# A change to a kernel

A Trainium2 kernel in Tile for eight cores. Each change is traced through the code before it is run; then its result is given, and at the end why.

## The inputs

From the reference program:

~~~python
kernel_name = 'mk_flamingo_gated_d1_seqx_r4_896e5e'
~~~

The reference program's inputs, by name, type and shape, before any split over the cores:

~~~text
x: bfloat16 [32, 256, 256]
ctx_1024: bfloat16 [32, 256, 256]
g_xattn: bfloat16 [1]
g_ffn: bfloat16 [1]
L0_xattn_Wq: bfloat16 [256, 256]
L0_xattn_bq: bfloat16 [256]
L0_xattn_Wk: bfloat16 [256, 256]
L0_xattn_bk: bfloat16 [256]
L0_xattn_Wv: bfloat16 [256, 256]
L0_xattn_bv: bfloat16 [256]
L0_xattn_Wo: bfloat16 [256, 256]
L0_xattn_bo: bfloat16 [256]
L0_ffn_w_gate: bfloat16 [768, 256]
L0_ffn_w_up: bfloat16 [768, 256]
L0_ffn_w_down: bfloat16 [256, 768]
~~~

## The kernel

This version passes the check below.

~~~python
import numpy as np
import ml_dtypes
import concourse.bass as bass
from concourse import mybir
F32 = mybir.dt.float32
BF = mybir.dt.bfloat16
I16 = mybir.dt.int16
U16 = mybir.dt.uint16
I8 = mybir.dt.int8
ALU = mybir.AluOpType
ACTF = mybir.ActivationFunctionType
AX = mybir.AxisListType
G8 = [list(range(8))]
W = 178
QMAX = 32767.0
def input_shard_spec():
    c = ("core_a", "core_b", "hbm")
    return {"x": (c, None, None), "ctx_1024": (c, None, None)}
def _consts():
    bf = ml_dtypes.bfloat16
    p = np.arange(128)
    ident = np.eye(128)
    perm = np.zeros((128, 128))
    perm[p, p ^ 8] = 1.0
    inv = 1.0 / 10000.0 ** (np.arange(0, 16, 2) / 16.0)
    f = np.arange(256)[:, None] * inv[None, :]
    emb = np.concatenate([f, f], -1)
    cos, sin = np.cos(emb).T, np.sin(emb).T
    sin = sin * np.where(np.arange(16) < 8, -1.0, 1.0)[:, None]
    cos, sin = np.tile(cos, (8, 1)), np.tile(sin, (8, 1))
    j = np.arange(W)
    m0 = (np.abs(p[:, None] - j[None]) <= 50)
    m1 = (np.abs(p[:, None] + 50 - j[None]) <= 50)
    ones = np.zeros((128, 2, 32))
    ones[:, 0, :16] = 1
    ones[:, 1, 16:] = 1
    big = np.concatenate([ident, perm, cos, sin, m0, m1, ones.reshape(128, 64)], 1).astype(bf)
    me = ((p // 16) % 2 == 0)
    f32 = np.concatenate([ident, np.stack([me, ~me], 1)], 1).astype(np.float32)
    return np.ascontiguousarray(big), np.ascontiguousarray(f32)
def kernel(tc, ins, outs):
    nc = tc.nc
    V, S, P, T = nc.vector, nc.scalar, nc.gpsimd, nc.tensor
    out = outs[0]
    big_np, f32_np = _consts()
    cb_d = nc.inline_tensor(big_np, name="cbig")
    cf_d = nc.inline_tensor(f32_np, name="cf32")
    NB = big_np.shape[1]
    with tc.sbuf_pool(name="c", bufs=1) as cp, tc.sbuf_pool(name="w", bufs=3) as wp, tc.psum_pool(name="ps", bufs=1) as pp:
        n = [0]
        def bigps(dt=F32, cols=1024):
            n[0] += 1
            return pp.tile([128, cols], dt, name=f"b{n[0]}", tag="big", bufs=3)
        def sps(shape, dt=F32):
            n[0] += 1
            return pp.tile(shape, dt, name=f"s{n[0]}", tag="g", bufs=2)
        g2 = cp.tile([128, 2], BF, name="g2")
        xt = cp.tile([128, 8, 256], BF, name="xt")
        ct = cp.tile([128, 8, 256], BF, name="ct", tag="L2")
        wn = cp.tile([128, 4, 2, 256], BF, name="wn")
        cb = cp.tile([128, NB], BF, name="cb")
        cf = cp.tile([128, 130], F32, name="cf")
        b4 = cp.tile([4, 128], BF, name="b4")
        bvo = cp.tile([128, 2, 256], BF, name="bvo")
        nc.sync.dma_start(out=cb[:], in_=cb_d[:, :])
        nc.sync.dma_start(out=ct[:], in_=ins["ctx_1024"].rearrange("b (h p) f -> p (b h) f", p=128))
        for i, k in enumerate(("Wk", "Wq", "Wv", "Wo")):
            nc.scalar.dma_start(out=wn[:, i], in_=ins["L0_xattn_" + k].rearrange("(c p) f -> p c f", p=128))
        nc.sync.dma_start(out=xt[:], in_=ins["x"].rearrange("b (h p) f -> p (b h) f", p=128))
        nc.sync.dma_start(out=cf[:], in_=cf_d[:, :])
        nc.scalar.dma_start(out=b4[0:2, :], in_=ins["L0_xattn_bk"].rearrange("(c p) -> c p", p=128))
        nc.scalar.dma_start(out=b4[2:4, :], in_=ins["L0_xattn_bq"].rearrange("(c p) -> c p", p=128))
        for i, k in enumerate(("bv", "bo")):
            nc.gpsimd.dma_start(out=bvo[:, i], in_=ins["L0_xattn_" + k][:].partition_broadcast(128))
        for i, k in enumerate(("g_xattn", "g_ffn")):
            nc.gpsimd.dma_start(out=g2[:, i : i + 1], in_=ins[k][:].partition_broadcast(128))
        wff = cp.tile([128, 3, 1536], BF, name="wff", tag="L1")
        for i, k in enumerate(("w_gate", "w_up")):
            nc.gpsimd.dma_start(out=wff[:, i].rearrange("p (c f) -> p c f", f=256), in_=ins["L0_ffn_" + k].rearrange("(c p) f -> p c f", p=128))
        nc.gpsimd.dma_start(out=wff[:, 2].rearrange("p (c f) -> p c f", f=768), in_=ins["L0_ffn_w_down"].rearrange("(c p) f -> p c f", p=128))
        ident, perm = cb[:, 0:128], cb[:, 128:256]
        cosT, sinT = cb[:, 256:512], cb[:, 512:768]
        mask = cb[:, 768 : 768 + 2 * W]
        ones2 = cb[:, 768 + 2 * W : 768 + 2 * W + 64].rearrange("p (a b) -> p a b", a=2)
        identf, me = cf[:, 0:128], cf[:, 128:130]
        th = cp.tile([128, 2], F32, name="th")
        S.activation(th[:], g2[:], ACTF.Tanh)
        S.preload_act_table_set("natural_log_exp_and_others")
        onesf = cp.tile([1, 128], F32, name="onesf")
        V.memset(onesf[:], 1.0)
        sblk = cp.tile([128, 3, 48], F32, name="sblk")
        sinv = cp.tile([128, 3, 48], F32, name="sinv")
        wq8 = cp.tile([128, 3, 48, 32], I8, name="wq8")
        wdq = cp.tile([128, 3, 48, 32], BF, name="wdq")
        for i in range(3):
            w3 = wff[:, i].rearrange("p (b k) -> p b k", k=32)
            V.tensor_reduce(out=sblk[:, i], in_=w3, axis=AX.X, op=ALU.max, apply_absolute_value=True)
            V.tensor_scalar(out=sblk[:, i], in0=sblk[:, i], scalar1=1.0 / 7.0, scalar2=1e-12, op0=ALU.mult, op1=ALU.max)
            V.reciprocal(sinv[:, i], sblk[:, i])
            V.tensor_tensor(out=wq8[:, i], in0=w3, in1=sinv[:, i].unsqueeze(2).to_broadcast([128, 48, 32]), op=ALU.mult)
            V.tensor_tensor(out=wdq[:, i], in0=wq8[:, i], in1=sblk[:, i].unsqueeze(2).to_broadcast([128, 48, 32]), op=ALU.mult)
        wgT = cp.tile([128, 2, 2, 768], BF, name="wgT")
        wdT = cp.tile([128, 6, 256], BF, name="wdT")
        for i in range(2):
            wv = wdq[:, i].rearrange("p b k -> p (b k)")
            for kc in range(2):
                ps = sps([128, 768], BF)
                for c in range(6):
                    T.transpose(ps[:, c * 128 : c * 128 + 128], wv[:, c * 256 + kc * 128 : c * 256 + kc * 128 + 128], ident)
                S.copy(wgT[:, i, kc], ps[:])
        wv = wdq[:, 2].rearrange("p b k -> p (b k)")
        for c0 in range(0, 6, 3):
            ps = sps([128, 768], BF)
            for c in range(3):
                for oc in range(2):
                    T.transpose(ps[:, c * 256 + oc * 128 : c * 256 + oc * 128 + 128], wv[:, oc * 768 + (c0 + c) * 128 : oc * 768 + (c0 + c) * 128 + 128], ident)
            S.copy(wdT[:, c0 : c0 + 3].rearrange("p c f -> p (c f)"), ps[:])
        wT = cp.tile([128, 4, 2, 2, 256], BF, name="wT")
        for i in range(4):
            nv = 2 if i < 2 else 1
            ps = sps([128, nv * 512], BF)
            for v in range(nv):
                for kc in range(2):
                    for oc in range(2):
                        o = v * 512 + kc * 256 + oc * 128
                        T.transpose(ps[:, o : o + 128], wn[:, i, oc, kc * 128 : kc * 128 + 128], perm if v else ident)
            V.tensor_copy(wT[:, i, 0:nv].rearrange("p v k f -> p (v k f)"), ps[:])
        bps = sps([128, 4], BF)
        T.transpose(bps[:], b4[:], ident[0:4, 0:4])
        bcol = cp.tile([128, 4], BF, name="bcol")
        V.tensor_copy(bcol[:], bps[:])
        bps2 = sps([128, 8])
        T.matmul(bps2[:, 0:4], lhsT=ident, rhs=bcol[:], start=True, stop=True)
        T.matmul(bps2[:, 4:8], lhsT=perm, rhs=bcol[:], start=True, stop=True)
        bias = cp.tile([128, 2, 4], F32, name="bias")
        V.tensor_copy(bias[:].rearrange("p a b -> p (a b)"), bps2[:])
        def layernorm(src, dst):
            st = cp.tile([128, 8, 6], F32, name=f"st{n[0]}")
            mv = cp.tile([128, 8, 2], F32, name=f"mv{n[0]}")
            rs = cp.tile([128, 8], F32, name=f"rs{n[0]}")
            for t in range(8):
                V.bn_stats(st[:, t], src[:, t])
                V.bn_aggr(mv[:, t], st[:, t])
            V.tensor_scalar_add(rs[:], mv[:, :, 1], 1e-5)
            S.activation(rs[:], rs[:], ACTF.Ln)
            S.activation(rs[:], rs[:], ACTF.Exp, scale=-0.5)
            for t in range(8):
                V.tensor_scalar(out=dst[:, t], in0=src[:, t], scalar1=mv[:, t, 0:1], scalar2=rs[:, t : t + 1], op0=ALU.subtract, op1=ALU.mult)
        xn = cp.tile([128, 8, 256], BF, name="xn", tag="L3")
        layernorm(xt, xn)
        def transpose_all(src, dst):
            for kc in range(2):
                ps = bigps(BF, 1024)
                for t in range(8):
                    T.transpose(ps[:, t * 128 : t * 128 + 128], src[:, t, kc * 128 : kc * 128 + 128], ident)
                dst(kc, ps)
        cT = cp.tile([128, 2, 1024], BF, name="cT", tag="L4")
        xT = cp.tile([128, 2, 1024], BF, name="xT")
        transpose_all(ct, lambda kc, ps: S.copy(cT[:, kc], ps[:]))
        transpose_all(xn, lambda kc, ps: S.copy(xT[:, kc], ps[:]))
        kT = cp.tile([128, 2, 1024], BF, name="kT")
        kE = cp.tile([128, 2, 2, 1024], BF, name="kE")
        qT = cp.tile([128, 2, 1024], BF, name="qT")
        for i, (src, dst) in enumerate(((cT, kT), (xT, qT))):
            for blk in range(2):
                for h in range(2):
                    ps = bigps()
                    for v in range(2):
                        for kc in range(2):
                            T.matmul(ps[:, v * 512 : v * 512 + 512], lhsT=wT[:, i, v, kc, blk * 128 : blk * 128 + 128], rhs=src[:, kc, h * 512 : h * 512 + 512], start=kc == 0, stop=kc == 1)
                    t1 = wp.tile([128, 512], BF, name="t1")
                    t2 = wp.tile([128, 512], BF, name="t2")
                    for v, (t_, tab) in enumerate(((t1, cosT), (t2, sinT))):
                        V.scalar_tensor_tensor(out=t_[:].rearrange("p (a b) -> p a b", a=2), in0=ps[:, v * 512 : v * 512 + 512].rearrange("p (a b) -> p a b", a=2), scalar=bias[:, v, i * 2 + blk : i * 2 + blk + 1], in1=tab.unsqueeze(1).to_broadcast([128, 2, 256]), op0=ALU.add, op1=ALU.mult)
                    d = dst[:, blk, h * 512 : h * 512 + 512]
                    V.tensor_add(d, t1[:], t2[:])
                    if i == 0:
                        for par in range(2):
                            P.tensor_scalar(out=kE[:, par, blk, h * 512 : h * 512 + 512], in0=d, scalar1=me[:, par : par + 1], scalar2=None, op0=ALU.mult)
        vp = cp.tile([128, 8, 8, 2, 32], BF, name="vp")
        P.memset(vp[:], 0.0)
        for t0 in range(0, 8, 2):
            ps = sps([128, 2, 256])
            for t in range(2):
                for kc in range(2):
                    T.matmul(ps[:, t], lhsT=cT[:, kc, (t0 + t) * 128 : (t0 + t) * 128 + 128], rhs=wT[:, 2, 0, kc], start=kc == 0, stop=kc == 1)
            for t in range(2):
                p4 = ps[:, t].rearrange("p (a b d) -> p a b d", b=2, d=16)
                b4v = bvo[:, 0].rearrange("p (a b d) -> p a b d", b=2, d=16)
                for par in range(2):
                    V.tensor_add(vp[:, t0 + t, :, par, par * 16 : par * 16 + 16], p4[:, :, par], b4v[:, :, par])
        oT = cp.tile([128, 2, 1024], BF, name="oT")
        for b in range(4):
            for blk in range(2):
                pex = {}
                for par in range(2):
                    tiles = [bigps(), bigps()]
                    for kt in range(2):
                        for rg in range(4):
                            o = (rg % 2) * 512 + kt * W
                            T.matmul(
                                tiles[rg // 2][:, o : o + W],
                                lhsT=kE[32 * rg : 32 * rg + 32, par, blk, b * 256 + kt * 128 : b * 256 + kt * 128 + 128],
                                rhs=qT[32 * rg : 32 * rg + 32, blk, b * 256 + kt * 78 : b * 256 + kt * 78 + W],
                                start=True, stop=True,
                            )
                    for rp in range(2):
                        e = wp.tile([128, 2, 2 * W], BF, name="e", bufs=6)
                        S.activation(e[:], tiles[rp][:].rearrange("p (a b) -> p a b", a=2)[:, :, 0 : 2 * W], ACTF.Exp, scale=0.25)
                        V.tensor_tensor(out=e[:], in0=e[:], in1=mask.unsqueeze(1).to_broadcast([128, 2, 2 * W]), op=ALU.mult)
                        pex[par, rp] = e
                pv = sps([128, 512])
                for par in range(2):
                    for kt in range(2):
                        for vd in range(2):
                            for rg in range(4):
                                T.matmul(
                                    pv[32 * rg : 32 * rg + 32, vd * 256 + kt * 78 : vd * 256 + kt * 78 + W],
                                    lhsT=ones2[:, par] if vd else vp[:, b * 2 + kt, blk * 4 + rg, par],
                                    rhs=pex[par, rg // 2][:, rg % 2, kt * W : kt * W + W],
                                    start=(par == 0 and kt == 0 and vd == 0),
                                    stop=(par == 1 and kt == 1 and vd == 1),
                                    skip_group_check=True,
                                    tile_position=(0, 32 * rg),
                                )
                ln = wp.tile([128, 256], F32, name="ln")
                S.activation(ln[:], pv[:, 256:512], ACTF.Ln)
                S.activation(ln[:], ln[:], ACTF.Exp, scale=-1.0)
                V.tensor_tensor(out=oT[:, blk, b * 256 : b * 256 + 256], in0=pv[:, 0:256], in1=ln[:], op=ALU.mult)
        xb = cp.tile([128, 8, 256], F32, name="xb")
        tbo = cp.tile([128, 256], F32, name="tbo")
        V.tensor_scalar(out=tbo[:], in0=bvo[:, 1], scalar1=th[:, 0:1], scalar2=None, op0=ALU.mult)
        P.tensor_tensor(out=xb[:], in0=xt[:], in1=tbo[:].unsqueeze(1).to_broadcast([128, 8, 256]), op=ALU.add)
        x1 = cp.tile([128, 8, 256], F32, name="x1")
        for t in range(0, 8, 2):
            ps = sps([128, 2, 256])
            for u in range(2):
                for blk in range(2):
                    T.matmul(ps[:, u], lhsT=oT[:, blk, (t + u) * 128 : (t + u) * 128 + 128], rhs=wT[:, 3, 0, blk], start=blk == 0, stop=blk == 1)
            V.scalar_tensor_tensor(out=x1[:, t : t + 2], in0=ps[:], scalar=th[:, 0:1], in1=xb[:, t : t + 2], op0=ALU.mult, op1=ALU.add)
        xn2 = cp.tile([128, 8, 256], BF, name="xn2")
        layernorm(x1, xn2)
        def gmax(loc, k):
            nm = f"gm{n[0]}"
            n[0] += 1
            ev = cp.tile([128, 8, k], F32, name=nm + "e")
            lm = cp.tile([128, k], F32, name=nm + "l")
            with tc.collective(replica_groups=G8, shared_outs=[ev[:]], sems=1) as cc:
                (recv,) = cc.sems
                inc = cc.remote_dma_broadcast_einops(ev[:], loc[:], remote_sem=recv, repeat="R p f -> S p R f")
                cc.wait_inc(recv, inc, acquire=[ev[:]])
            V.tensor_reduce(out=lm[:], in_=ev[:].rearrange("p r k -> p k r"), axis=AX.X, op=ALU.max)
            row = cp.tile([1, k], F32, name=nm + "r")
            ps = sps([1, k, 128])
            for i in range(k):
                T.transpose(ps[:, i], lm[:, i : i + 1], identf)
            V.tensor_reduce(out=row[:], in_=ps[:], axis=AX.X, op=ALU.max)
            ps2 = sps([128, k])
            T.matmul(ps2[:], lhsT=onesf[:], rhs=row[:], start=True, stop=True)
            g = cp.tile([128, k], F32, name=nm + "g")
            V.tensor_copy(g[:], ps2[:])
            return g
        sc = lambda nm: cp.tile([128, 1], F32, name=nm)
        def ts(o, i, s1, s2, op0, op1):
            V.tensor_scalar(out=o[:], in0=i, scalar1=s1, scalar2=s2, op0=op0, op1=op1)
        l1 = cp.tile([128, 1], F32, name="l1")
        V.tensor_reduce(out=l1[:], in_=xn2[:].rearrange("p a b -> p (a b)"), axis=AX.X, op=ALU.max, apply_absolute_value=True)
        gx = gmax(l1, 1)
        sx, isx = sc("sx"), sc("isx")
        ts(sx, gx[:], 1.0 / QMAX, 1e-12, ALU.mult, ALU.max)
        V.reciprocal(isx[:], sx[:])
        xi = cp.tile([128, 2, 1024], I16, name="xi", tag="L2")
        xq = cp.tile([128, 2, 1024], BF, name="xq", tag="L4")
        def xquant(kc, ps):
            V.tensor_scalar(out=xi[:, kc], in0=ps[:], scalar1=isx[:], scalar2=None, op0=ALU.mult)
            V.tensor_copy(xq[:, kc], xi[:, kc])
        transpose_all(xn2, xquant)
        gb = cp.tile([128, 2, 6, 1024], BF, name="gb", tag="L5")
        st2 = cp.tile([128, 2, 6], F32, name="st2")
        for c in range(6):
            for i in range(2):
                ps = bigps()
                for kc in range(2):
                    for h in range(2):
                        T.matmul(ps[:, h * 512 : h * 512 + 512], lhsT=wgT[:, i, kc, c * 128 : c * 128 + 128], rhs=xq[:, kc, h * 512 : h * 512 + 512], start=kc == 0, stop=kc == 1)
                S.copy(gb[:, i, c], ps[:])
                V.tensor_reduce(out=st2[:, i, c : c + 1], in_=ps[:], axis=AX.X, op=ALU.max, apply_absolute_value=True)
        l2 = cp.tile([128, 2], F32, name="l2")
        V.tensor_reduce(out=l2[:], in_=st2[:], axis=AX.X, op=ALU.max)
        ggu = gmax(l2, 2)
        sgu = cp.tile([128, 2], F32, name="sgu")
        isgu = cp.tile([128, 2], F32, name="isgu")
        cgu = cp.tile([128, 2], F32, name="cgu")
        V.tensor_scalar(out=sgu[:], in0=ggu[:], scalar1=sx[:], scalar2=1.0 / QMAX, op0=ALU.mult, op1=ALU.mult)
        V.tensor_scalar(out=sgu[:], in0=sgu[:], scalar1=1e-12, scalar2=None, op0=ALU.max)
        V.reciprocal(isgu[:], sgu[:])
        V.tensor_scalar(out=cgu[:], in0=isgu[:], scalar1=sx[:], scalar2=None, op0=ALU.mult)
        hsg = sc("hsg")
        ts(hsg, sgu[:, 0:1], 0.5, None, ALU.mult, ALU.bypass)
        gq = gb[:, 0].bitcast(I16)
        uq = gb[:, 1].bitcast(I16)
        hb = cp.tile([128, 6, 1024], BF, name="hb")
        st3 = cp.tile([128, 6], F32, name="st3")
        for c in range(6):
            V.tensor_scalar(out=gq[:, c], in0=gb[:, 0, c], scalar1=cgu[:, 0:1], scalar2=None, op0=ALU.mult)
            tt = wp.tile([128, 1024], F32, name="tt")
            S.activation(tt[:], gq[:, c], ACTF.Tanh, scale=hsg[:])
            sq = wp.tile([128, 1024], U16, name="sq", bufs=2)
            P.tensor_scalar(out=sq[:], in0=tt[:], scalar1=32768.0, scalar2=32768.0, op0=ALU.mult, op1=ALU.add)
            V.tensor_tensor(out=hb[:, c], in0=gq[:, c], in1=sq[:], op=ALU.mult)
            V.tensor_reduce(out=st3[:, c : c + 1], in_=hb[:, c], axis=AX.X, op=ALU.max, apply_absolute_value=True)
            V.tensor_scalar(out=uq[:, c], in0=gb[:, 1, c], scalar1=cgu[:, 1:2], scalar2=None, op0=ALU.mult)
        l3 = sc("l3")
        V.tensor_reduce(out=l3[:], in_=st3[:], axis=AX.X, op=ALU.max)
        gh = gmax(l3, 1)
        fh, sh, ish, ch = sc("fh"), sc("sh"), sc("ish"), sc("ch")
        ts(fh, sgu[:, 0:1], 1.0 / 65536.0, None, ALU.mult, ALU.bypass)
        V.tensor_scalar(out=sh[:], in0=gh[:], scalar1=fh[:], scalar2=1.0 / QMAX, op0=ALU.mult, op1=ALU.mult)
        ts(sh, sh[:], 1e-12, None, ALU.max, ALU.bypass)
        V.reciprocal(ish[:], sh[:])
        V.tensor_tensor(out=ch[:], in0=fh[:], in1=ish[:], op=ALU.mult)
        pb = hb
        st4 = cp.tile([128, 6], F32, name="st4")
        for c in range(6):
            hq = wp.tile([128, 1024], I16, name="hq", bufs=2)
            V.tensor_scalar(out=hq[:], in0=hb[:, c], scalar1=ch[:], scalar2=None, op0=ALU.mult)
            V.tensor_tensor(out=pb[:, c], in0=hq[:], in1=uq[:, c], op=ALU.mult)
            V.tensor_reduce(out=st4[:, c : c + 1], in_=pb[:, c], axis=AX.X, op=ALU.max, apply_absolute_value=True)
        l4 = sc("l4")
        V.tensor_reduce(out=l4[:], in_=st4[:], axis=AX.X, op=ALU.max)
        gp = gmax(l4, 1)
        fp, so, iso, co, to = sc("fp"), sc("so"), sc("iso"), sc("co"), sc("to")
        V.tensor_tensor(out=fp[:], in0=sh[:], in1=sgu[:, 1:2], op=ALU.mult)
        V.tensor_scalar(out=so[:], in0=gp[:], scalar1=fp[:], scalar2=1.0 / QMAX, op0=ALU.mult, op1=ALU.mult)
        ts(so, so[:], 1e-12, None, ALU.max, ALU.bypass)
        V.reciprocal(iso[:], so[:])
        V.tensor_tensor(out=co[:], in0=fp[:], in1=iso[:], op=ALU.mult)
        V.tensor_tensor(out=to[:], in0=so[:], in1=th[:, 1:2], op=ALU.mult)
        oi = hb[:].bitcast(I16)
        oq = cp.tile([128, 6, 1024], BF, name="oq", tag="L1")
        for h in range(2):
            hs = slice(h * 512, h * 512 + 512)
            for c in range(6):
                V.tensor_scalar(out=oi[:, c, hs], in0=pb[:, c, hs], scalar1=co[:], scalar2=None, op0=ALU.mult)
                S.copy(oq[:, c, hs], oi[:, c, hs])
        res = cp.tile([128, 8, 256], BF, name="res", tag="L3")
        every = cp.tile([128, 8, 8, 256], BF, name="every", tag="L5")
        for t in range(0, 8, 2):
            ps = sps([128, 2, 256])
            for u in range(2):
                for c in range(6):
                    T.matmul(ps[:, u], lhsT=oq[:, c, (t + u) * 128 : (t + u) * 128 + 128], rhs=wdT[:, c], start=c == 0, stop=c == 5)
            V.scalar_tensor_tensor(out=res[:, t : t + 2], in0=ps[:], scalar=to[:], in1=x1[:, t : t + 2], op0=ALU.mult, op1=ALU.add)
            ev = every[:, :, t : t + 2, :]
            with tc.collective(replica_groups=G8, shared_outs=[ev], sems=1) as cc:
                (recv,) = cc.sems
                inc = cc.remote_dma_broadcast_einops(ev, res[:, t : t + 2], remote_sem=recv, repeat="R p t f -> S p R t f")
                cc.wait_inc(recv, inc, acquire=[ev])
            for r in range(8):
                nc.sync.dma_start(out=out[r * 4 + t // 2].rearrange("(h p) f -> p h f", p=128), in_=every[:, r, t : t + 2, :])
~~~

## The check

Each version is built for the chip and then run in the instruction-level simulator with its race detector on. The run must end, and the outputs must be finite and agree with the reference within bounds. A version can fail by a data race, a semaphore race, a deadlock, NaN or inf, wrong values, a read of memory that it has not written, or a refusal by the build. The simulator fills memory that was never written with NaN and refuses most reads of bytes that still belong to an earlier tile. Tile gives a tile its slot at its first write; tiles of one tag take their slots in the order in which the code first writes them, while other ready work may be reordered; a deadlock over slots is found when the kernel is built.

## Change 1, to the kernel above

~~~diff
--- before.py
+++ after.py
@@ -15,7 +15,7 @@
 QMAX = 32767.0
 def input_shard_spec():
     c = ("core_a", "core_b", "hbm")
-    return {"x": (c, None, None), "ctx_1024": (c, None, None)}
+    return {"x": (c, None, None), "ctx_1024": (c, None, None), "L0_ffn_w_gate": (c, None), "L0_ffn_w_up": (c, None), "L0_ffn_w_down": (None, c)}
 def _consts():
     bf = ml_dtypes.bfloat16
     p = np.arange(128)
@@ -31,10 +31,11 @@
     j = np.arange(W)
     m0 = (np.abs(p[:, None] - j[None]) <= 50)
     m1 = (np.abs(p[:, None] + 50 - j[None]) <= 50)
+    mneg = np.where(np.concatenate([m0, m1], 1), 0.0, -240000.0)
     ones = np.zeros((128, 2, 32))
     ones[:, 0, :16] = 1
     ones[:, 1, 16:] = 1
-    big = np.concatenate([ident, perm, cos, sin, m0, m1, ones.reshape(128, 64)], 1).astype(bf)
+    big = np.concatenate([ident, perm, cos, sin, mneg, ones.reshape(128, 64)], 1).astype(bf)
     me = ((p // 16) % 2 == 0)
     f32 = np.concatenate([ident, np.stack([me, ~me], 1)], 1).astype(np.float32)
     return np.ascontiguousarray(big), np.ascontiguousarray(f32)
@@ -54,69 +55,55 @@
         def sps(shape, dt=F32):
             n[0] += 1
             return pp.tile(shape, dt, name=f"s{n[0]}", tag="g", bufs=2)
+        table = [None]
+        def act(o, i, f, **kw):
+            r = S.activation(o, i, f, **kw)
+            tc.add_manual_dep(r.ins, table[0].ins.name, mybir.DependencyInfo(mybir.DependencyClass.NoSync, mybir.DependencyReason.DATA), reason="act table")
+            return r
         g2 = cp.tile([128, 2], BF, name="g2")
         xt = cp.tile([128, 8, 256], BF, name="xt")
         ct = cp.tile([128, 8, 256], BF, name="ct", tag="L2")
         wn = cp.tile([128, 4, 2, 256], BF, name="wn")
         cb = cp.tile([128, NB], BF, name="cb")
         cf = cp.tile([128, 130], F32, name="cf")
-        b4 = cp.tile([4, 128], BF, name="b4")
-        bvo = cp.tile([128, 2, 256], BF, name="bvo")
+        b6 = cp.tile([6, 128], BF, name="b6")
+        bo = cp.tile([128, 256], BF, name="bo")
+        wff = cp.tile([128, 704], BF, name="wff")
+        def lw(i, k):
+            nc.scalar.dma_start(out=wn[:, i], in_=ins["L0_xattn_" + k].rearrange("(c p) f -> p c f", p=128))
+        def lx(dst, k, h):
+            nc.sync.dma_start(out=dst[:, 4 * h : 4 * h + 4], in_=ins[k][2 * h : 2 * h + 2].rearrange("b (h p) f -> p (b h) f", p=128))
         nc.sync.dma_start(out=cb[:], in_=cb_d[:, :])
-        nc.sync.dma_start(out=ct[:], in_=ins["ctx_1024"].rearrange("b (h p) f -> p (b h) f", p=128))
-        for i, k in enumerate(("Wk", "Wq", "Wv", "Wo")):
-            nc.scalar.dma_start(out=wn[:, i], in_=ins["L0_xattn_" + k].rearrange("(c p) f -> p c f", p=128))
-        nc.sync.dma_start(out=xt[:], in_=ins["x"].rearrange("b (h p) f -> p (b h) f", p=128))
+        lw(0, "Wk")
+        lx(ct, "ctx_1024", 0)
+        lx(xt, "x", 0)
+        lw(1, "Wq")
+        for i, k in enumerate(("bk", "bq", "bv")):
+            nc.gpsimd.dma_start(out=b6[2 * i : 2 * i + 2, :], in_=ins["L0_xattn_" + k].rearrange("(c p) -> c p", p=128))
+        lw(2, "Wv")
         nc.sync.dma_start(out=cf[:], in_=cf_d[:, :])
-        nc.scalar.dma_start(out=b4[0:2, :], in_=ins["L0_xattn_bk"].rearrange("(c p) -> c p", p=128))
-        nc.scalar.dma_start(out=b4[2:4, :], in_=ins["L0_xattn_bq"].rearrange("(c p) -> c p", p=128))
-        for i, k in enumerate(("bv", "bo")):
-            nc.gpsimd.dma_start(out=bvo[:, i], in_=ins["L0_xattn_" + k][:].partition_broadcast(128))
+        lx(ct, "ctx_1024", 1)
+        lx(xt, "x", 1)
+        lw(3, "Wo")
+        table[0] = S.preload_act_table_set("natural_log_exp_and_others")
+        vp = cp.tile([128, 8, 8, 2, 32], BF, name="vp")
+        V.memset(vp[:], 0.0)
+        V.memset(wff[96:128, 0:512], 0.0)
         for i, k in enumerate(("g_xattn", "g_ffn")):
             nc.gpsimd.dma_start(out=g2[:, i : i + 1], in_=ins[k][:].partition_broadcast(128))
-        wff = cp.tile([128, 3, 1536], BF, name="wff", tag="L1")
+        nc.gpsimd.dma_start(out=bo[:], in_=ins["L0_xattn_bo"][:].partition_broadcast(128))
         for i, k in enumerate(("w_gate", "w_up")):
-            nc.gpsimd.dma_start(out=wff[:, i].rearrange("p (c f) -> p c f", f=256), in_=ins["L0_ffn_" + k].rearrange("(c p) f -> p c f", p=128))
-        nc.gpsimd.dma_start(out=wff[:, 2].rearrange("p (c f) -> p c f", f=768), in_=ins["L0_ffn_w_down"].rearrange("(c p) f -> p c f", p=128))
+            nc.gpsimd.dma_start(out=wff[0:96, i * 256 : i * 256 + 256], in_=ins["L0_ffn_" + k][:, :])
+        nc.gpsimd.dma_start(out=wff[:, 512:704].rearrange("p (c f) -> p c f", f=96), in_=ins["L0_ffn_w_down"].rearrange("(c p) f -> p c f", p=128))
         ident, perm = cb[:, 0:128], cb[:, 128:256]
-        cosT, sinT = cb[:, 256:512], cb[:, 512:768]
-        mask = cb[:, 768 : 768 + 2 * W]
+        tab = cb[:, 256:768].rearrange("p (v f) -> p v f", v=2)
+        mneg = cb[:, 768 : 768 + 2 * W]
         ones2 = cb[:, 768 + 2 * W : 768 + 2 * W + 64].rearrange("p (a b) -> p a b", a=2)
         identf, me = cf[:, 0:128], cf[:, 128:130]
-        th = cp.tile([128, 2], F32, name="th")
-        S.activation(th[:], g2[:], ACTF.Tanh)
-        S.preload_act_table_set("natural_log_exp_and_others")
         onesf = cp.tile([1, 128], F32, name="onesf")
         V.memset(onesf[:], 1.0)
-        sblk = cp.tile([128, 3, 48], F32, name="sblk")
-        sinv = cp.tile([128, 3, 48], F32, name="sinv")
-        wq8 = cp.tile([128, 3, 48, 32], I8, name="wq8")
-        wdq = cp.tile([128, 3, 48, 32], BF, name="wdq")
-        for i in range(3):
-            w3 = wff[:, i].rearrange("p (b k) -> p b k", k=32)
-            V.tensor_reduce(out=sblk[:, i], in_=w3, axis=AX.X, op=ALU.max, apply_absolute_value=True)
-            V.tensor_scalar(out=sblk[:, i], in0=sblk[:, i], scalar1=1.0 / 7.0, scalar2=1e-12, op0=ALU.mult, op1=ALU.max)
-            V.reciprocal(sinv[:, i], sblk[:, i])
-            V.tensor_tensor(out=wq8[:, i], in0=w3, in1=sinv[:, i].unsqueeze(2).to_broadcast([128, 48, 32]), op=ALU.mult)
-            V.tensor_tensor(out=wdq[:, i], in0=wq8[:, i], in1=sblk[:, i].unsqueeze(2).to_broadcast([128, 48, 32]), op=ALU.mult)
-        wgT = cp.tile([128, 2, 2, 768], BF, name="wgT")
-        wdT = cp.tile([128, 6, 256], BF, name="wdT")
-        for i in range(2):
-            wv = wdq[:, i].rearrange("p b k -> p (b k)")
-            for kc in range(2):
-                ps = sps([128, 768], BF)
-                for c in range(6):
-                    T.transpose(ps[:, c * 128 : c * 128 + 128], wv[:, c * 256 + kc * 128 : c * 256 + kc * 128 + 128], ident)
-                S.copy(wgT[:, i, kc], ps[:])
-        wv = wdq[:, 2].rearrange("p b k -> p (b k)")
-        for c0 in range(0, 6, 3):
-            ps = sps([128, 768], BF)
-            for c in range(3):
-                for oc in range(2):
-                    T.transpose(ps[:, c * 256 + oc * 128 : c * 256 + oc * 128 + 128], wv[:, oc * 768 + (c0 + c) * 128 : oc * 768 + (c0 + c) * 128 + 128], ident)
-            S.copy(wdT[:, c0 : c0 + 3].rearrange("p c f -> p (c f)"), ps[:])
         wT = cp.tile([128, 4, 2, 2, 256], BF, name="wT")
-        for i in range(4):
+        def wtrans(i, eng):
             nv = 2 if i < 2 else 1
             ps = sps([128, nv * 512], BF)
             for v in range(nv):
@@ -124,122 +111,224 @@
                     for oc in range(2):
                         o = v * 512 + kc * 256 + oc * 128
                         T.transpose(ps[:, o : o + 128], wn[:, i, oc, kc * 128 : kc * 128 + 128], perm if v else ident)
-            V.tensor_copy(wT[:, i, 0:nv].rearrange("p v k f -> p (v k f)"), ps[:])
-        bps = sps([128, 4], BF)
-        T.transpose(bps[:], b4[:], ident[0:4, 0:4])
-        bcol = cp.tile([128, 4], BF, name="bcol")
+            eng(wT[:, i, 0:nv].rearrange("p v k f -> p (v k f)"), ps[:])
+        cT = cp.tile([128, 2, 1024], BF, name="cT", tag="L4")
+        xT = cp.tile([128, 2, 1024], BF, name="xT")
+        def trans_half(src, dst, h, eng):
+            ps = sps([128, 2, 512], BF)
+            for kc in range(2):
+                for t in range(4):
+                    T.transpose(ps[:, kc, t * 128 : t * 128 + 128], src[:, 4 * h + t, kc * 128 : kc * 128 + 128], ident)
+            eng(dst[:, :, h * 512 : h * 512 + 512], ps[:])
+        def layernorm(src, dst, t0, nt):
+            n[0] += 1
+            st = cp.tile([128, nt, 6], F32, name=f"st{n[0]}")
+            mv = cp.tile([128, nt, 2], F32, name=f"mv{n[0]}")
+            rs = cp.tile([128, nt], F32, name=f"rs{n[0]}")
+            for t in range(nt):
+                V.bn_stats(st[:, t], src[:, t0 + t])
+                V.bn_aggr(mv[:, t], st[:, t])
+            V.tensor_scalar_add(rs[:], mv[:, :, 1], 1e-5)
+            act(rs[:], rs[:], ACTF.Ln)
+            act(rs[:], rs[:], ACTF.Exp, scale=-0.5)
+            for t in range(nt):
+                V.tensor_scalar(out=dst[:, t0 + t], in0=src[:, t0 + t], scalar1=mv[:, t, 0:1], scalar2=rs[:, t : t + 1], op0=ALU.subtract, op1=ALU.mult)
+        xn = cp.tile([128, 8, 256], BF, name="xn", tag="L3")
+        wtrans(0, S.copy)
+        trans_half(ct, cT, 0, S.copy)
+        layernorm(xt, xn, 0, 4)
+        wtrans(1, V.tensor_copy)
+        bps = sps([128, 6], BF)
+        T.transpose(bps[:], b6[:], ident[0:6, 0:6])
+        bcol = cp.tile([128, 6], BF, name="bcol")
         V.tensor_copy(bcol[:], bps[:])
         bps2 = sps([128, 8])
-        T.matmul(bps2[:, 0:4], lhsT=ident, rhs=bcol[:], start=True, stop=True)
-        T.matmul(bps2[:, 4:8], lhsT=perm, rhs=bcol[:], start=True, stop=True)
+        T.matmul(bps2[:, 0:4], lhsT=ident, rhs=bcol[:, 0:4], start=True, stop=True)
+        T.matmul(bps2[:, 4:8], lhsT=perm, rhs=bcol[:, 0:4], start=True, stop=True)
         bias = cp.tile([128, 2, 4], F32, name="bias")
         V.tensor_copy(bias[:].rearrange("p a b -> p (a b)"), bps2[:])
-        def layernorm(src, dst):
-            st = cp.tile([128, 8, 6], F32, name=f"st{n[0]}")
-            mv = cp.tile([128, 8, 2], F32, name=f"mv{n[0]}")
-            rs = cp.tile([128, 8], F32, name=f"rs{n[0]}")
-            for t in range(8):
-                V.bn_stats(st[:, t], src[:, t])
-                V.bn_aggr(mv[:, t], st[:, t])
-            V.tensor_scalar_add(rs[:], mv[:, :, 1], 1e-5)
-            S.activation(rs[:], rs[:], ACTF.Ln)
-            S.activation(rs[:], rs[:], ACTF.Exp, scale=-0.5)
-            for t in range(8):
-                V.tensor_scalar(out=dst[:, t], in0=src[:, t], scalar1=mv[:, t, 0:1], scalar2=rs[:, t : t + 1], op0=ALU.subtract, op1=ALU.mult)
-        xn = cp.tile([128, 8, 256], BF, name="xn", tag="L3")
-        layernorm(xt, xn)
-        def transpose_all(src, dst):
-            for kc in range(2):
-                ps = bigps(BF, 1024)
-                for t in range(8):
-                    T.transpose(ps[:, t * 128 : t * 128 + 128], src[:, t, kc * 128 : kc * 128 + 128], ident)
-                dst(kc, ps)
-        cT = cp.tile([128, 2, 1024], BF, name="cT", tag="L4")
-        xT = cp.tile([128, 2, 1024], BF, name="xT")
-        transpose_all(ct, lambda kc, ps: S.copy(cT[:, kc], ps[:]))
-        transpose_all(xn, lambda kc, ps: S.copy(xT[:, kc], ps[:]))
         kT = cp.tile([128, 2, 1024], BF, name="kT")
         kE = cp.tile([128, 2, 2, 1024], BF, name="kE")
         qT = cp.tile([128, 2, 1024], BF, name="qT")
-        for i, (src, dst) in enumerate(((cT, kT), (xT, qT))):
-            for blk in range(2):
-                for h in range(2):
-                    ps = bigps()
-                    for v in range(2):
-                        for kc in range(2):
-                            T.matmul(ps[:, v * 512 : v * 512 + 512], lhsT=wT[:, i, v, kc, blk * 128 : blk * 128 + 128], rhs=src[:, kc, h * 512 : h * 512 + 512], start=kc == 0, stop=kc == 1)
-                    t1 = wp.tile([128, 512], BF, name="t1")
-                    t2 = wp.tile([128, 512], BF, name="t2")
-                    for v, (t_, tab) in enumerate(((t1, cosT), (t2, sinT))):
-                        V.scalar_tensor_tensor(out=t_[:].rearrange("p (a b) -> p a b", a=2), in0=ps[:, v * 512 : v * 512 + 512].rearrange("p (a b) -> p a b", a=2), scalar=bias[:, v, i * 2 + blk : i * 2 + blk + 1], in1=tab.unsqueeze(1).to_broadcast([128, 2, 256]), op0=ALU.add, op1=ALU.mult)
-                    d = dst[:, blk, h * 512 : h * 512 + 512]
-                    V.tensor_add(d, t1[:], t2[:])
-                    if i == 0:
-                        for par in range(2):
-                            P.tensor_scalar(out=kE[:, par, blk, h * 512 : h * 512 + 512], in0=d, scalar1=me[:, par : par + 1], scalar2=None, op0=ALU.mult)
-        vp = cp.tile([128, 8, 8, 2, 32], BF, name="vp")
-        P.memset(vp[:], 0.0)
-        for t0 in range(0, 8, 2):
+        def qk(i, h, blk, on_act):
+            src, dst = ((cT, kT), (xT, qT))[i]
+            hs = slice(h * 512, h * 512 + 512)
+            ps = bigps()
+            for v in range(2):
+                for kc in range(2):
+                    T.matmul(ps[:, v * 512 : v * 512 + 512], lhsT=wT[:, i, v, kc, blk * 128 : blk * 128 + 128], rhs=src[:, kc, hs], start=kc == 0, stop=kc == 1)
+            t = wp.tile([128, 2, 2, 256], BF, name="t", bufs=3)
+            if on_act:
+                kb = wp.tile([128, 2, 2, 256], BF, name="kb", bufs=3)
+                for v in range(2):
+                    act(kb[:, v], ps[:, v * 512 : v * 512 + 512].rearrange("p (a b) -> p a b", a=2), ACTF.Identity, bias=bias[:, v, i * 2 + blk : i * 2 + blk + 1])
+                V.tensor_tensor(out=t[:], in0=kb[:], in1=tab.unsqueeze(2).to_broadcast([128, 2, 2, 256]), op=ALU.mult)
+            else:
+                for v in range(2):
+                    V.scalar_tensor_tensor(out=t[:, v], in0=ps[:, v * 512 : v * 512 + 512].rearrange("p (a b) -> p a b", a=2), scalar=bias[:, v, i * 2 + blk : i * 2 + blk + 1], in1=tab[:, v].unsqueeze(1).to_broadcast([128, 2, 256]), op0=ALU.add, op1=ALU.mult)
+            d = dst[:, blk, hs]
+            V.tensor_add(d.rearrange("p (a b) -> p a b", a=2), t[:, 0], t[:, 1])
+            if i == 0:
+                for par in range(2):
+                    V.tensor_scalar(out=kE[:, par, blk, hs], in0=d, scalar1=me[:, par : par + 1], scalar2=None, op0=ALU.mult)
+        def vproj(t0):
             ps = sps([128, 2, 256])
             for t in range(2):
                 for kc in range(2):
                     T.matmul(ps[:, t], lhsT=cT[:, kc, (t0 + t) * 128 : (t0 + t) * 128 + 128], rhs=wT[:, 2, 0, kc], start=kc == 0, stop=kc == 1)
-            for t in range(2):
-                p4 = ps[:, t].rearrange("p (a b d) -> p a b d", b=2, d=16)
-                b4v = bvo[:, 0].rearrange("p (a b d) -> p a b d", b=2, d=16)
-                for par in range(2):
-                    V.tensor_add(vp[:, t0 + t, :, par, par * 16 : par * 16 + 16], p4[:, :, par], b4v[:, :, par])
+            p5 = ps[:].rearrange("p t (a b d) -> p t a b d", b=2, d=16)
+            for par in range(2):
+                V.tensor_copy(vp[:, t0 : t0 + 2, :, par, par * 16 : par * 16 + 16], p5[:, :, :, par])
         oT = cp.tile([128, 2, 1024], BF, name="oT")
-        for b in range(4):
-            for blk in range(2):
-                pex = {}
-                for par in range(2):
-                    tiles = [bigps(), bigps()]
-                    for kt in range(2):
+        pex = {}
+        def scores(b, blk):
+            for par in range(2):
+                tiles = [bigps(), bigps()]
+                for rg in range(4):
+                    o = (rg % 2) * 512
+                    T.matmul(tiles[rg // 2][:, o : o + 2 * W], lhsT=ident, rhs=mneg, start=True, stop=False, skip_group_check=True)
+                for kt in range(2):
+                    for rg in range(4):
+                        o = (rg % 2) * 512 + kt * W
+                        T.matmul(
+                            tiles[rg // 2][:, o : o + W],
+                            lhsT=kE[32 * rg : 32 * rg + 32, par, blk, b * 256 + kt * 128 : b * 256 + kt * 128 + 128],
+                            rhs=qT[32 * rg : 32 * rg + 32, blk, b * 256 + kt * 78 : b * 256 + kt * 78 + W],
+                            start=False, stop=kt == 1, skip_group_check=True,
+                        )
+                for rp in range(2):
+                    e = wp.tile([128, 2, 2 * W], BF, name="e", bufs=10)
+                    act(e[:], tiles[rp][:].rearrange("p (a b) -> p a b", a=2)[:, :, 0 : 2 * W], ACTF.Exp, scale=0.25)
+                    pex[b, blk, par, rp] = e
+        def pvs(b, blk):
+            pv = sps([128, 512])
+            for par in range(2):
+                for kt in range(2):
+                    for vd in range(2):
                         for rg in range(4):
-                            o = (rg % 2) * 512 + kt * W
                             T.matmul(
-                                tiles[rg // 2][:, o : o + W],
-                                lhsT=kE[32 * rg : 32 * rg + 32, par, blk, b * 256 + kt * 128 : b * 256 + kt * 128 + 128],
-                                rhs=qT[32 * rg : 32 * rg + 32, blk, b * 256 + kt * 78 : b * 256 + kt * 78 + W],
-                                start=True, stop=True,
+                                pv[32 * rg : 32 * rg + 32, vd * 256 + kt * 78 : vd * 256 + kt * 78 + W],
+                                lhsT=ones2[:, par] if vd else vp[:, b * 2 + kt, blk * 4 + rg, par],
+                                rhs=pex[b, blk, par, rg // 2][:, rg % 2, kt * W : kt * W + W],
+                                start=(par == 0 and kt == 0 and vd == 0),
+                                stop=(par == 1 and kt == 1 and vd == 1),
+                                skip_group_check=True,
+                                tile_position=(0, 32 * rg),
                             )
-                    for rp in range(2):
-                        e = wp.tile([128, 2, 2 * W], BF, name="e", bufs=6)
-                        S.activation(e[:], tiles[rp][:].rearrange("p (a b) -> p a b", a=2)[:, :, 0 : 2 * W], ACTF.Exp, scale=0.25)
-                        V.tensor_tensor(out=e[:], in0=e[:], in1=mask.unsqueeze(1).to_broadcast([128, 2, 2 * W]), op=ALU.mult)
-                        pex[par, rp] = e
-                pv = sps([128, 512])
-                for par in range(2):
-                    for kt in range(2):
-                        for vd in range(2):
-                            for rg in range(4):
-                                T.matmul(
-                                    pv[32 * rg : 32 * rg + 32, vd * 256 + kt * 78 : vd * 256 + kt * 78 + W],
-                                    lhsT=ones2[:, par] if vd else vp[:, b * 2 + kt, blk * 4 + rg, par],
-                                    rhs=pex[par, rg // 2][:, rg % 2, kt * W : kt * W + W],
-                                    start=(par == 0 and kt == 0 and vd == 0),
-                                    stop=(par == 1 and kt == 1 and vd == 1),
-                                    skip_group_check=True,
-                                    tile_position=(0, 32 * rg),
-                                )
-                ln = wp.tile([128, 256], F32, name="ln")
-                S.activation(ln[:], pv[:, 256:512], ACTF.Ln)
-                S.activation(ln[:], ln[:], ACTF.Exp, scale=-1.0)
-                V.tensor_tensor(out=oT[:, blk, b * 256 : b * 256 + 256], in0=pv[:, 0:256], in1=ln[:], op=ALU.mult)
+            ln = wp.tile([128, 256], F32, name="ln")
+            act(ln[:], pv[:, 256:512], ACTF.Ln)
+            act(ln[:], ln[:], ACTF.Exp, scale=-1.0)
+            V.tensor_tensor(out=oT[:, blk, b * 256 : b * 256 + 256], in0=pv[:, 0:256], in1=ln[:], op=ALU.mult)
         xb = cp.tile([128, 8, 256], F32, name="xb")
         tbo = cp.tile([128, 256], F32, name="tbo")
-        V.tensor_scalar(out=tbo[:], in0=bvo[:, 1], scalar1=th[:, 0:1], scalar2=None, op0=ALU.mult)
-        P.tensor_tensor(out=xb[:], in0=xt[:], in1=tbo[:].unsqueeze(1).to_broadcast([128, 8, 256]), op=ALU.add)
+        th = cp.tile([128, 2], F32, name="th")
         x1 = cp.tile([128, 8, 256], F32, name="x1")
-        for t in range(0, 8, 2):
+        xn2 = cp.tile([128, 8, 256], BF, name="xn2")
+        xnT = cp.tile([128, 2, 1024], BF, name="xnT")
+        st1 = cp.tile([128, 4], F32, name="st1")
+        def oproj(b):
+            t = 2 * b
             ps = sps([128, 2, 256])
             for u in range(2):
                 for blk in range(2):
                     T.matmul(ps[:, u], lhsT=oT[:, blk, (t + u) * 128 : (t + u) * 128 + 128], rhs=wT[:, 3, 0, blk], start=blk == 0, stop=blk == 1)
             V.scalar_tensor_tensor(out=x1[:, t : t + 2], in0=ps[:], scalar=th[:, 0:1], in1=xb[:, t : t + 2], op0=ALU.mult, op1=ALU.add)
-        xn2 = cp.tile([128, 8, 256], BF, name="xn2")
-        layernorm(x1, xn2)
+            layernorm(x1, xn2, t, 2)
+        def xtrans(b):
+            t = 2 * b
+            V.tensor_reduce(out=st1[:, b : b + 1], in_=xn2[:, t : t + 2].rearrange("p a b -> p (a b)"), axis=AX.X, op=ALU.max, apply_absolute_value=True)
+            ps = sps([128, 2, 256], BF)
+            for kc in range(2):
+                for u in range(2):
+                    T.transpose(ps[:, kc, u * 128 : u * 128 + 128], xn2[:, t + u, kc * 128 : kc * 128 + 128], ident)
+            S.copy(xnT[:, :, b * 256 : b * 256 + 256], ps[:])
+        qk(0, 0, 0, True)
+        trans_half(xn, xT, 0, V.tensor_copy)
+        qk(1, 0, 0, True)
+        wtrans(2, S.copy)
+        scores(0, 0)
+        qk(0, 0, 1, True)
+        qk(1, 0, 1, True)
+        vproj(0)
+        scores(0, 1)
+        e2 = cp.tile([128, 2], F32, name="e2")
+        V.tensor_scalar(out=e2[:], in0=g2[:], scalar1=2.0, scalar2=60.0, op0=ALU.mult, op1=ALU.min)
+        act(e2[:], e2[:], ACTF.Exp)
+        V.tensor_scalar_add(e2[:], e2[:], 1.0)
+        V.reciprocal(e2[:], e2[:])
+        V.tensor_scalar(out=th[:], in0=e2[:], scalar1=-2.0, scalar2=1.0, op0=ALU.mult, op1=ALU.add)
+        pvs(0, 0)
+        wtrans(3, V.tensor_copy)
+        ps = sps([128, 256])
+        for kc in range(2):
+            T.matmul(ps[:], lhsT=bcol[:, 4 + kc : 5 + kc].to_broadcast([128, 128]), rhs=wT[:, 3, 0, kc], start=kc == 0, stop=kc == 1)
+        V.tensor_tensor(out=tbo[:], in0=ps[:], in1=bo[:], op=ALU.add)
+        V.tensor_scalar(out=tbo[:], in0=tbo[:], scalar1=th[:, 0:1], scalar2=None, op0=ALU.mult)
+        P.tensor_tensor(out=xb[:], in0=xt[:], in1=tbo[:].unsqueeze(1).to_broadcast([128, 8, 256]), op=ALU.add)
+        layernorm(xt, xn, 4, 4)
+        trans_half(ct, cT, 1, V.tensor_copy)
+        trans_half(xn, xT, 1, V.tensor_copy)
+        vproj(2)
+        scores(1, 0)
+        pvs(0, 1)
+        qk(0, 1, 0, False)
+        qk(1, 1, 0, False)
+        oproj(0)
+        scores(1, 1)
+        pvs(1, 0)
+        xtrans(0)
+        sblk = cp.tile([128, 22], F32, name="sblk")
+        sinv = cp.tile([128, 22], F32, name="sinv")
+        wq8 = cp.tile([128, 22, 32], I8, name="wq8")
+        wdq = cp.tile([128, 704], BF, name="wdq")
+        w3 = wff[:].rearrange("p (b k) -> p b k", k=32)
+        V.tensor_reduce(out=sblk[:], in_=w3, axis=AX.X, op=ALU.max, apply_absolute_value=True)
+        V.tensor_scalar(out=sblk[:], in0=sblk[:], scalar1=1.0 / 7.0, scalar2=1e-12, op0=ALU.mult, op1=ALU.max)
+        V.reciprocal(sinv[:], sblk[:])
+        V.tensor_tensor(out=wq8[:], in0=w3, in1=sinv[:].unsqueeze(2).to_broadcast([128, 22, 32]), op=ALU.mult)
+        V.tensor_tensor(out=wdq[:].rearrange("p (b k) -> p b k", k=32), in0=wq8[:], in1=sblk[:].unsqueeze(2).to_broadcast([128, 22, 32]), op=ALU.mult)
+        sgu_w = cp.tile([128, 4, 96], BF, name="sgu_w")
+        sd_w = cp.tile([16, 1536], BF, name="sd_w")
+        wgu = cp.tile([128, 4, 8, 96], BF, name="wgu")
+        wdT = cp.tile([128, 6, 256], BF, name="wdT")
+        ps = sps([128, 4, 96], BF)
+        for i in range(4):
+            T.transpose(ps[:, i], wdq[0:96, i * 128 : i * 128 + 128], ident[0:96, 0:96])
+        V.tensor_copy(sgu_w[:], ps[:])
+        for hf in range(2):
+            ps = sps([16, 768], BF)
+            for c in range(3):
+                for oc in range(2):
+                    o = 512 + oc * 96
+                    T.transpose(ps[:, c * 256 + oc * 128 : c * 256 + oc * 128 + 128], wdq[:, o : o + 96].rearrange("p (j c) -> p c j", c=6)[:, 3 * hf + c], ident)
+            V.tensor_copy(sd_w[:, hf * 768 : hf * 768 + 768], ps[:])
+        wd2 = wdT[:].rearrange("p c f -> p (c f)")
+        with tc.collective(replica_groups=G8, shared_outs=[wgu[:], wd2], sems=2) as cc:
+            r1, r2 = cc.sems
+            i1 = cc.remote_dma_broadcast_einops(wgu[:], sgu_w[:], remote_sem=r1, repeat="R p a f -> S p a R f")
+            i2 = cc.remote_dma_broadcast_einops(wd2, sd_w[:], remote_sem=r2, repeat="R j f -> S (R j) f")
+            cc.wait_inc(r1, i1, acquire=[wgu[:]])
+            cc.wait_inc(r2, i2, acquire=[wd2])
+        qk(0, 1, 1, False)
+        qk(1, 1, 1, False)
+        vproj(4)
+        scores(2, 0)
+        pvs(1, 1)
+        oproj(1)
+        scores(2, 1)
+        pvs(2, 0)
+        xtrans(1)
+        vproj(6)
+        scores(3, 0)
+        pvs(2, 1)
+        oproj(2)
+        scores(3, 1)
+        pvs(3, 0)
+        xtrans(2)
+        pvs(3, 1)
+        oproj(3)
+        table[0] = S.preload_act_table_set("exp_and_others")
+        xtrans(3)
         def gmax(loc, k):
             nm = f"gm{n[0]}"
             n[0] += 1
@@ -264,25 +353,25 @@
         def ts(o, i, s1, s2, op0, op1):
             V.tensor_scalar(out=o[:], in0=i, scalar1=s1, scalar2=s2, op0=op0, op1=op1)
         l1 = cp.tile([128, 1], F32, name="l1")
-        V.tensor_reduce(out=l1[:], in_=xn2[:].rearrange("p a b -> p (a b)"), axis=AX.X, op=ALU.max, apply_absolute_value=True)
+        V.tensor_reduce(out=l1[:], in_=st1[:], axis=AX.X, op=ALU.max)
         gx = gmax(l1, 1)
         sx, isx = sc("sx"), sc("isx")
         ts(sx, gx[:], 1.0 / QMAX, 1e-12, ALU.mult, ALU.max)
         V.reciprocal(isx[:], sx[:])
         xi = cp.tile([128, 2, 1024], I16, name="xi", tag="L2")
         xq = cp.tile([128, 2, 1024], BF, name="xq", tag="L4")
-        def xquant(kc, ps):
-            V.tensor_scalar(out=xi[:, kc], in0=ps[:], scalar1=isx[:], scalar2=None, op0=ALU.mult)
-            V.tensor_copy(xq[:, kc], xi[:, kc])
-        transpose_all(xn2, xquant)
+        for h in range(2):
+            hs = slice(h * 512, h * 512 + 512)
+            V.tensor_scalar(out=xi[:, :, hs], in0=xnT[:, :, hs], scalar1=isx[:], scalar2=None, op0=ALU.mult)
+            V.tensor_copy(xq[:, :, hs], xi[:, :, hs])
         gb = cp.tile([128, 2, 6, 1024], BF, name="gb", tag="L5")
         st2 = cp.tile([128, 2, 6], F32, name="st2")
-        for c in range(6):
-            for i in range(2):
+        for i in range(2):
+            for c in range(6):
                 ps = bigps()
                 for kc in range(2):
                     for h in range(2):
-                        T.matmul(ps[:, h * 512 : h * 512 + 512], lhsT=wgT[:, i, kc, c * 128 : c * 128 + 128], rhs=xq[:, kc, h * 512 : h * 512 + 512], start=kc == 0, stop=kc == 1)
+                        T.matmul(ps[:, h * 512 : h * 512 + 512], lhsT=wgu[:, i * 2 + kc].rearrange("p r f -> p (r f)").rearrange("p (m c) -> p c m", c=6)[:, c], rhs=xq[:, kc, h * 512 : h * 512 + 512], start=kc == 0, stop=kc == 1)
                 S.copy(gb[:, i, c], ps[:])
                 V.tensor_reduce(out=st2[:, i, c : c + 1], in_=ps[:], axis=AX.X, op=ALU.max, apply_absolute_value=True)
         l2 = cp.tile([128, 2], F32, name="l2")
~~~

### Trace

**1. Hunks, in order.**
- Shard spec: gate and up are cut on axis 0, down on axis 1.
- `_consts`: additive `mneg` replaces the 0/1 mask; NB stays 1188.
- `act` adds a NoSync edge to a table preload.
- Loads are split into halves; `b4` becomes `b6`, `bvo` becomes `bo`; `wff` is [128, 704] and leaves tag L1; `vp` is zeroed on VectorE.
- Full-weight quantisation goes. `wtrans`, `trans_half`, `layernorm(t0, nt)`, `qk`, `vproj`, `scores`, `pvs`, `oproj` and `xtrans` are interleaved. Tag `e` goes from 6 to 10 bufs; `kb`, `t` and `xnT` are new.
- Local weight quantisation, then a two-semaphore collective into `wgu` and `wdT`.
- `l1` reads `st1`, `xq` reads `xnT`, and the gate/up `lhsT` is strided.

**2. Shards and hidden order.** Gate is 768×256, so 96 rows per core fill `wff[0:96, i*256 : i*256 + 256]`. `V.memset(wff[96:128, 0:512], 0.0)` fills the rest, and down fills columns 512 to 703 on all partitions. No byte of `w3` is unwritten. Zero rows give scale 1e-12, reciprocal 1e12 and product 0, so no NaN arises. The gate `lhsT` for chunk c takes hidden m*6+c. For down, core R holds hidden R*96+j*6+c = (R*16+j)*6+c, and `"R j f -> S (R j) f"` puts it at partition R*16+j = m. The halves hf=0 and hf=1 cover c=0..2 and 3..5. Both sides use the same permutation.

**3. Mask in PSUM.** The `ident` matmul writes 356 columns of a bank with `start=True`; the kt=0 and kt=1 matmuls add to columns 0..177 and 178..355 with `start=False`. Is a second clear issued in that bank? No: rg 0 and 1 use two banks of tile 0, rg 2 and 3 two banks of tile 1. Each bank sees only one 32-row tile besides the full-array matmul. The Trainium skill's warning concerns two different row tiles in one bank, and matmuls complete in program order. A masked element becomes about -60000 after the 0.25 scale, and Exp gives 0.

**4. Bias of V and the tanh.** Softmax weights sum to 1, so leaving bv out of `vp` adds Wo·bv later. `bcol[:, 4 + kc : 5 + kc]` holds the bv halves from `b6` rows 4 and 5, and `tbo` adds that product to `bo`. `th` = 1 - 2/(exp(2g)+1), with the argument capped at 60, stays finite. Its writer precedes `tbo` and `oproj(0)`.

**5. Order of producers.** First trip: `scores(0, 0)` needs `kE` and `qT` for h=0, blk=0, written by `qk(0, 0, 0, True)` and `qk(1, 0, 0, True)`. Middle: `scores(2, 1)` needs h=1, blk=1, written after the collective. `pvs(2, 0)` reads `vp` 4 and 5 from `vproj(4)`. Last: `pvs(3, 1)` reads 6 and 7 from `vproj(6)`. All precede their reads.

**6. Slots.** `e`: `scores(0, 0)` and `scores(0, 1)` hold 8; `pvs(0, 0)` frees 4 before `scores(1, 0)`. In code order the live count never exceeds 8 of 10. PSUM: tag `big` is 3×2 banks, tag `g` is 2×1 bank (the largest are 2 KiB), 8 in all. Every `g` tile has its last reader in the code before the next `g` tile is first written, so no slot cycle appears.

**7. Names.** `n` is 1 after `wtrans(0)`, 2 after `trans_half`, and 3 inside the first `layernorm`, which therefore names a tile `st3`; a later tile is also `st3`. If they share a slot, the first is finished long before the second is written. The larger shape is 96 bytes, so this is harmless.

**8. Tables.** Could the second preload move above an Ln? Its printed edges do not forbid that. The Trainium skill says the back end puts a load before each activation that needs one, so the effect is on time. Whether the preload's return value carries `.ins` is not shown.

**9. Collective.** The two broadcasts have separate semaphores, each met by its own `wait_inc` with `acquire`. `wgu` and `wdT` have no earlier user on any core.

**10. Operands.** `kb * tab` has three free dimensions with a zero step on the middle one; GpSimd touches no PSUM; the memset starts at partition 96. Nothing here is illegal.

**11. SBUF space.** Growth is several KiB: does the total still fit? Bytes per partition, one slot per tag and buf:
- Eleven 4096-byte slots (`xt`, L2, `wn`, L4, `xT`, L3, `kT`, `qT`, `oT`, `xn2`, `xnT`): 45056.
- Five of 8192 (`vp`, `wT`, `kE`, `xb`, `x1`): 40960, giving 86016.
- L5 (`every`): 32768, giving 118784.
- `hb` and L1 (`oq`), 12288 each: 143360.
- `cb` 2376, `cf` 520, `b6` 256, `bo` 512, `onesf` 512, `tbo` 1024, `wff` 1408: 149968.
- `wq8` 704, `wdq` 1408, `sblk` and `sinv` 176: 152256.
- `sgu_w` 768, `sd_w` 3072, `wgu` 6144, `wdT` 3072: 165312.
- Pool `w`: `t` 6144, `kb` 6144, `e` 10×1424 = 14240, `ln` 3072, `tt` 12288, `sq` 4096, `hq` 4096: 50080, giving 215392.

Small statistics and scalars add between 1 and 3 KiB. The Trainium skill gives about 208 KiB usable, 212992 bytes. The large tiles alone are 2400 bytes above it.

**12. The same count on the earlier code.** Without `xnT`, separate `wff`, `sgu_w`, `sd_w`, `kb` and four `e` slots, but with `sblk`, `sinv`, `wq8` and `wdq` at 14976 and `bvo` at 1024, and with `t1` and `t2` equal to `t` in bytes, the large tiles come to about 207400. With small tiles that is near 209500, under 212992. So the count agrees with code that builds, and the change crosses the limit. `wff` leaving L1 does not shrink L1, because `oq` is 12288 there.

**13. Weighing.** Data flow, masks, permutation, semaphores and slots close. The one open fault is space: both pools are open together to the end, and their sum exceeds the usable partition by roughly 3 to 5 KiB. It would be met at build time, before any schedule matters. The remaining doubt is the exact usable size, and whether the allocator reserves each tag for the whole pool. The forecast is a refusal for lack of SBUF; failing that, a pass, with the `wd2` broadcast the riskiest access, closed by `cc.wait_inc(r2, i2, acquire=[wd2])`.

Verdict before the run: the build refuses it (chance of passing: 39 in 100).

### Result

The version was refused by the build.

~~~text
ValueError: Not enough space for pool "w" with 49.0625 kb per partition, max_allocated=0 in MemoryType.SB. There was 44.125 kb per partition left
Pool allocated at kernel.py:57
~~~

## Trying a fix

Step 11 found this: pool "w" needs 49.0625 kb, its sum with `e` padded, and 44.125 kb is left beside "c". A repair must free 4.9375 kb. `wgu`, dead before `oq` is written, takes 6 kb and fits inside tag L1; no buffering is lost.

~~~diff
--- before.py
+++ after.py
@@ -290,5 +290,5 @@
         sgu_w = cp.tile([128, 4, 96], BF, name="sgu_w")
         sd_w = cp.tile([16, 1536], BF, name="sd_w")
-        wgu = cp.tile([128, 4, 8, 96], BF, name="wgu")
+        wgu = cp.tile([128, 4, 8, 96], BF, name="wgu", tag="L1")
         wdT = cp.tile([128, 6, 256], BF, name="wdT")
         ps = sps([128, 4, 96], BF)
~~~

Tag L1 stays at 12288 bytes, so 50.125 kb should remain for the 49.0625 kb asked. `wgu` is written first in the tag, and `oq` waits for the gate and up matmuls, on which it already depends through `gmax`. `every` in L5 already shows a shared destination in a shared tag. The main risk is a second fault in the mask, weight broadcasts or numerics that the space error hid; the spare is only about 1 kb. Chance of passing: 77 in 100.

The patched version passed the check.

The run confirms that 6 KiB less in pool "c" is enough, and that no second fault in the mask, the weight broadcasts or the numerics stops the check; the patched version was not run on a chip. The patch cures the fault for the check and gives up no part of the change. Its single hunk was tested alone. `xb` (8192 bytes, last read by `oproj(3)`) could share the slot of `oq` instead; that was not run.

## Why change 1 failed

Pools open together must fit one partition, each tag costing its largest padded tile times `bufs`; the build refuses a kernel whose pools do not fit. What protected the earlier kernel was a smaller "w": no `kb`, and `e` with `bufs=6`, 38336 bytes in all. The change adds 11904 there, while the large tiles of "c" shrink by only 3840.

On a chip. The build refuses this version, so no program exists and nothing reaches a chip.

The trace in hindsight. The forecast of a refusal was right. Step 11 decided it by adding both pools in bytes, and step 12 made it credible by running the same count on code that builds. One slip in step 11: "`e` 10×1424 = 14240" leaves out padding; the slot is 1440, so `e` takes 14400, pool "w" 50240 rather than 50080, and with that the listed tiles exceed 212992 by 2560, not 2400. `cb`, `cf`, `sblk` and `sinv` are listed unpadded too, 64 bytes short together. The conclusion stands: step 13's "roughly 3 to 5 KiB" contains the reported shortage. If the limit is 208 KiB, pool "c" takes 167808, so its remaining tiles and padding come to 2496, inside step 11's range. The result settles the second of step 13's doubts: the size asked for "w" is the sum over every tag, so each tag is reserved for the whole pool. The message does not print the exact usable size. Step 8's unseen `.ins` is settled by the patched version, which keeps those lines and passes.

To carry over. When a change adds or enlarges tiles, raises `bufs` or takes a tile out of a shared tag, add up every pool open at once in padded bytes times `bufs`, against the usable partition, and repeat the sum on the code that builds to calibrate it.
